# A change to a kernel

A Trainium2 kernel in raw Bass. Each change is traced through the code before it is run; then its result is given, and at the end why.

## The inputs

From the reference program:

~~~python
kernel_name = 'mk_sandwich_d1_jaxref_r8_91a45b'
~~~

The reference program's inputs, by name, type and shape:

~~~text
L0_attn_hidden_states: float32 [4, 512, 512]
L0_attn_q_codes: int32 [512, 4096]
L0_attn_q_scales: float32 [4, 4096]
L0_attn_k_codes: int32 [512, 1024]
L0_attn_k_scales: float32 [4, 1024]
L0_attn_v_codes: int32 [512, 1024]
L0_attn_v_scales: float32 [4, 1024]
L0_attn_o_codes: int32 [4096, 512]
L0_attn_o_scales: float32 [32, 512]
L0_ffn_gate_w: int32 [1376, 512]
L0_ffn_gate_s: float32 [1376]
L0_ffn_up_w: int32 [1376, 512]
L0_ffn_up_s: float32 [1376]
L0_ffn_down_w: int32 [512, 1376]
L0_ffn_down_s: float32 [512]
~~~

## The kernel

This version passes the check below. Parts that the changes do not touch are left out, as marked.

~~~python
from contextlib import ExitStack
import concourse.bass as bass
from concourse import mybir
F32 = mybir.dt.float32
F16 = mybir.dt.float16
I32 = mybir.dt.int32
ALU = mybir.AluOpType
ACT = mybir.ActivationFunctionType
AX = mybir.AxisListType.X
P = 128
NB, S, D = 4, 512, 512
NH, NKV, HD = 32, 8, 128
GS = 128
HG = NH // NKV
KT = D // P
TT = S // P
NT = NB * TT
UNITS = NKV * NB
QW, KW = HG * HD, HD
GW = QW + 2 * KW
DFF = 1376
FT = -(-DFF // P)
FLAST = DFF - (FT - 1) * P
EPS = 1e-5
X_UP = 16.0
W_UP = 1024.0
P_UP = 4096.0
O_UP = 16.0
H_DOWN = 1.0 / 16.0
QK_UP = 16.0
SCORE_SCALE = float(HD) ** -0.5 / (QK_UP * QK_UP)
MASKED = 32768.0
GROUPS = ((3,), (2,), (1, 0))
NG = len(GROUPS)
S_AT = {3: (0, 0), 2: (1, 0), 1: (2, 0), 0: (2, 256)}
T_AT = {3: (0, 0), 2: (1, 0), 1: (0, 0), 0: (0, 256)}
P_AT = {3: 0, 2: 512, 1: 896, 0: 1152}
PW = 1280
DONE = (1, 2, 4)
FULL = ((("K",), ("V",)), ((), ("Q0",)), (("Q1",), ("Q2",)), ((), ("Q3",)))
LAST = ((("Y0",), ()), (("Y1",), ("X0",)), (("Y2",), ("X1",)), (("Y3",), ("X2",)))
START = ("K", "V", "Q0", "Q1", "Q2", "Q3")
def sequence(slots):
    return tuple(x for a, b in slots for x in ("O0", "O1") + a + ("O2",) + b + ("O3",))
def pieces_before(U):
    return len(START) * (U + 1)
def outs_before(U):
    return 16 * U - 4
def act_takes(piece):
    return 1 if piece == "V" else 2
def act_before(U):
    return 11 * (U + 1)
def rope_index(V, piece):
    return 5 * V + (0 if piece == "K" else 1 + int(piece[1]))
def after(eng, sem, value):
    if isinstance(value, int) and value <= 0:
        return
    eng.wait_ge(sem, value)
def flat(ap):
    return ap.rearrange("p a w -> p (a w)")
def layer(nc, x, q_codes, q_scales, k_codes, k_scales, v_codes, v_scales, o_codes, o_scales,
          gate_t, gate_s, up_t, up_s, down_t, down_s, cos_t, sin_t, ident_in, mask_in, out):
    ctx = ExitStack()
    with ctx:
        def sem(name):
            return ctx.enter_context(nc.semaphore(name))
        def psum(name, shape):
            return ctx.enter_context(nc.psum_tensor(name, shape, F32))
        def sb(name, shape, dt, where=ctx):
            return where.enter_context(nc.sbuf_tensor(name, shape, dt))
# ... lines 71 to 73 left out
        ps_p = psum("ps_p", [P, 2, 512])
# ... lines 75 to 159 left out
        piece_dve = sem("piece_dve")
# ... lines 161 to 176 left out
        o_ps = sem("o_ps")
# ... lines 178 to 199 left out
        def _(sp):
            def load_x(b):
                sp.dma_start(xs[:, b * TT:(b + 1) * TT, :],
                             x[b].rearrange("(t p) d -> p t d", p=P)).then_inc(x_in[b], 16)
# ... lines 204 to 214 left out
            def load_o(m, buf):
                after(sp, o_cent, m - 1)
                sp.sem_inc(sp_passed)
                H = m & (NH - 1)
                sp.dma_start(o_code[:, buf, :], o_codes[bass.ds(H * P, P), :]).then_inc(o_in[buf], 16)
# ... lines 220 to 242 left out
            sp.dma_start(down_f[:, :], down_s.rearrange("(a d) -> a d", a=1).to_broadcast([P, D])).then_inc(sc_in, 16)
            def unit(U, r):
                load_w(U + 6, r % 2)
                load_o(U + 5, (r + 1) % 2)
# ... lines 247 to 249 left out
            def load_res(t):
                after(sp, m_res, t - 1)
                sp.dma_start(xres[:, t % 2, :], x[t // TT, (t % TT) * P:(t % TT + 1) * P, :]).then_inc(res_in[t % 2], 16)
            sp.wait_ge(rot_sum, 5 * UNITS)
            for t in range(TT):
                load_res(t)
# ... lines 256 to 266 left out
        def _(pool):
            pool.memset(minus_half[:, :], -0.5).then_inc(half_set, 1)
            pool.wait_ge(half_set, 1)
            def rstd_batch(b):
                pool.wait_ge(ln_ve, b + 1)
                pool.tensor_tensor(rstd[:, :], ve[:, :], minus_half[:, :], ALU.pow).then_inc(ln_rstd, 1)
            def dequant_w(n, buf):
                pool.wait_ge(w_in[buf], 96 * ((n >> 1) + 1))
                after(pool, w_lod, n)
                pool.sem_inc(pool_passed)
                pool.tensor_scalar(w_val[:, :], w_code[:, buf, :], -8.0, 1.0, ALU.add, ALU.mult).then_inc(w_cent, 1)
                pool.wait_ge(w_cent, n - KT + 1)
                pool.tensor_tensor(w_val[:, :], w_val[:, :], w_scale[:, buf, :], ALU.mult).then_inc(w_prod, 1)
            def rotate(V, vpar, piece, acted, taken):
                buf = rope_index(vpar, piece) % 2
                pool.wait_ge(piece_act, acted)
                pool.tensor_tensor(swap[:, buf, :], swap[:, buf, :], sin[:, :], ALU.mult).then_inc(sin_done, 1)
                pool.wait_ge(piece_dve, taken)
                pool.wait_ge(sin_done, rope_index(V, piece) + 1)
                pool.tensor_tensor(rot[:, buf, :], rot[:, buf, :], swap[:, buf, :], ALU.add).then_inc(rot_sum, 1)
            def normalise(n, hp):
                pool.wait_ge(inv_done, n + 1)
                pool.sem_inc(pool_passed)
                for group in GROUPS:
                    for i in group:
                        a = P_AT[i]
                        t = prob[:, hp, a:a + (i + 1) * P]
                        pool.tensor_scalar(t, t, inv_sum[:, hp, i:i + 1], P_UP, ALU.mult, ALU.mult).then_inc(norm_done, 1)
            def start_piece(j):
                if START[j] != "V":
                    rotate(0, 0, START[j], sum(map(act_takes, START[:j + 1])), j + 1)
            rstd_batch(0)
            for b in range(NB):
                pool.memset(y[:, b, :, :], 0.0).then_inc(y_zero, 1)
            rstd_batch(1)
            pool.wait_ge(table_in, 64)
            start_piece(0)
            start_piece(1)
# ... lines 305 to 311 left out
            normalise(0, 0)
            pool.wait_ge(xt_lo, NT)
            pool.dma_start(gate_w[:, :, :], gate_t.rearrange("(k p) f -> p k f", p=P)).then_inc(ffn_in, 16)
            pool.dma_start(up_w[:, :, :], up_t.rearrange("(k p) f -> p k f", p=P)).then_inc(ffn_in, 16)
            full = (FT - 1) * P
            pool.dma_start(down_w[:, 0:FT - 1, :], down_t[0:full, :].rearrange("(k p) f -> p k f", p=P)).then_inc(ffn_in, 16)
            pool.dma_start(down_w[0:FLAST, FT - 1, :], down_t[full:DFF, :]).then_inc(ffn_in, 16)
            def power(q):
                pool.wait_ge(m_ve, q + 1)
                pool.tensor_tensor(rstd[:, q % 4:q % 4 + 1], ve[:, q % 4:q % 4 + 1], minus_half[:, 0:1],
                                   ALU.pow).then_inc(m_rstd, 1)
            def unit(U, r, slots, last=False):
                taken, acted = pieces_before(U), act_before(U)
                for h in range(HG):
                    if not (last and h == HG - 1):
                        normalise(U * HG + h + 1, (h + 1) % 2)
                    for piece in slots[h][0] + slots[h][1]:
                        if piece[0] == "Y":
                            power(2 * int(piece[1]))
                            power(2 * int(piece[1]) + 1)
                        if piece[0] in "XY":
                            continue
                        taken, acted = taken + 1, acted + act_takes(piece)
                        if piece != "V":
                            rotate(U + 1, (r + 1) % 2, piece, acted, taken)
                    if h == 1 and not last:
                        dequant_w(U + 5, (r + 1) % 2)
            with pool.Fori(0, UNITS // 2 - 1) as p:
                for r in range(2):
                    unit(2 * p + r, r, FULL)
            unit(UNITS - 2, 0, FULL)
            unit(UNITS - 1, 1, LAST, last=True)
            for q in range(2 * TT, 3 * NT):
                power(q)
        @block.scalar
        def _(act):
            def w_high(n):
                act.wait_ge(w_prod, n + 1)
                act.activation(flat(w_hi[:, bass.ds(n & (2 * KT - 1), 1), :]), w_val[:, :], ACT.Copy,
                               scale=W_UP).then_inc(w_hid, 1)
            def o_centre(m, buf):
                act.wait_ge(o_in[buf], 16 * ((m >> 1) + 1))
                act.activation(flat(wo[:, bass.ds(m & (2 * HG - 1), 1), :]), o_code[:, buf, :], ACT.Copy,
                               bias=-8.0).then_inc(o_cent, 1)
            def xt_high(b):
                for t in range(b * TT, (b + 1) * TT):
                    act.wait_ge(xt_ps, t + 1)
                    act.activation(x_hi[:, :, t * P:(t + 1) * P],
                                   ps_t[:, t % 2, :].rearrange("p (k c) -> p k c", k=KT),
                                   ACT.Copy, scale=X_UP).then_inc(xt_hi, 1)
            def rope_high(V, vpar, piece):
                buf = rope_index(vpar, piece) % 2
                if piece == "K":
                    dst = k_hi[:, vpar, :]
                    after(act, s_ps, (V - 1) * HG * NG)
                else:
                    dst = q_hi[:, int(piece[1]), :]
                    after(act, s_ps, ((V - 1) * HG + int(piece[1]) + 1) * NG)
                act.wait_ge(rot_sum, rope_index(V, piece) + 1)
                act.activation(dst, rot[:, buf, :], ACT.Copy).then_inc(rot_hi, 1)
            def take(V, vpar, piece, bank, n):
                act.wait_ge(piece_ps, n + 1)
                if piece == "V":
                    after(act, ot_ps, (V - 1) * HG)
                    act.activation(v_hi[:, vpar, :], ps_p[:, bank, :], ACT.Copy,
                                   scale=1.0 / (X_UP * W_UP)).then_inc(piece_act, 1)
                else:
                    buf = rope_index(vpar, piece) % 2
                    after(act, rot_sum, rope_index(V, piece) - 1)
                    act.activation(swap[0:64, buf, :], ps_p[64:128, bank, :], ACT.Copy).then_inc(piece_act, 1)
                    act.activation(swap[64:128, buf, :], ps_p[0:64, bank, :], ACT.Copy).then_inc(piece_act, 1)
            def start_piece(j):
                take(0, 0, START[j], j % 2, j)
                if j and START[j - 1] != "V":
                    rope_high(0, 0, START[j - 1])
            def exps(n, hp):
                act.wait_ge(bias_done, n + 1)
                after(act, t_ps, (n - 1) * NG)
                for group in GROUPS:
                    for i in group:
                        bank, col = S_AT[i]
                        w = (i + 1) * P
                        act.activation(prob[:, hp, P_AT[i]:P_AT[i] + w], ps_s[:, bank, col:col + w], ACT.Exp,
                                       bias=exp_bias[:, hp, i:i + 1], scale=SCORE_SCALE,
                                       accum_out=exp_sum[:, hp, i:i + 1]).then_inc(exp_done, 1)
            def pt_high(n, g):
                act.wait_ge(t_ps, n * NG + g + 1)
                after(act, ot_ps, n)
                for i in GROUPS[g]:
                    bank, col = T_AT[i]
                    act.activation(pt_hi[:, 0:i + 1, i * P:(i + 1) * P],
                                   ps_t[:, bank, col:col + (i + 1) * P].rearrange("p (j c) -> p j c", j=i + 1),
                                   ACT.Copy).then_inc(pt_hid, 1)
            def ot_high(n, hp):
                act.wait_ge(ot_ps, n + 1)
                after(act, o_ps, (n - 1) * KT)
                act.activation(ot_hi[:, hp, :], ps_o[:, :], ACT.Copy, scale=O_UP / P_UP).then_inc(ot_hid, 1)
            def xn_high(t, bank):
                act.wait_ge(m_xt, t + 1)
                act.activation(x_hi[:, :, t * P:(t + 1) * P], bank.rearrange("p (k c) -> p k c", k=KT),
                               ACT.Copy, scale=X_UP).then_inc(m_xhi, 1)
# ... lines 413 to 432 left out
            for m in range(4):
                o_centre(m, m % 2)
            act.wait_ge(sc_in, 80)
            act.mul(gate_f[:, 0:FT - 1], gate_f[:, 0:FT - 1], 1.0 / X_UP).then_inc(sc_cv, 1)
            act.mul(gate_f[0:FLAST, FT - 1:FT], gate_f[0:FLAST, FT - 1:FT], 1.0 / X_UP).then_inc(sc_cv, 1)
            act.mul(up_f[:, 0:FT - 1], up_f[:, 0:FT - 1], H_DOWN / X_UP).then_inc(sc_cv, 1)
            act.mul(up_f[0:FLAST, FT - 1:FT], up_f[0:FLAST, FT - 1:FT], H_DOWN / X_UP).then_inc(sc_cv, 1)
            act.mul(down_f[:, :], down_f[:, :], 1.0 / H_DOWN).then_inc(sc_cv, 1)
            def unit(U, r, slots, pending, last=False):
                names = sequence(slots)
                idx, m, vpar = 0, pieces_before(U), (r + 1) % 2
                for h in range(HG):
                    n = U * HG + h
                    before, behind = slots[h]
                    if not (isinstance(n, int) and n == 0):
                        ot_high(n - 1, (h + 1) % 2)
                    pt_high(n, 0)
                    pt_high(n, 1)
                    if not (last and h == HG - 1):
                        exps(n + 1, (h + 1) % 2)
                    if pending:
                        rope_high(*pending)
                        pending = None
                    idx += 2
                    for piece in before:
                        if piece[0] in "KVQ":
                            take(U + 1, vpar, piece, idx % 2, m)
                            m = m + 1
                        idx += 1
                    pt_high(n, 2)
                    for piece in before:
                        if piece[0] in "KQ":
                            rope_high(U + 1, vpar, piece)
                    idx += 1
                    for piece in behind:
                        if piece[0] in "KVQ":
                            take(U + 1, vpar, piece, idx % 2, m)
                            m = m + 1
                        if piece[0] in "KQ":
                            pending = (U + 1, vpar, piece)
                        if piece[0] == "X":
                            xn_high(int(piece[1]), ps_p[:, idx % 2, :])
                        idx += 1
                    idx += 1
                    if h == 2 and not last:
                        act.wait_ge(piece_ps, pieces_before(U))
                        w_high(U + 5)
                    if h == 3 and not last:
                        after(act, o_ps, outs_before(U) + 4)
                        o_centre(U + 4, r % 2)
            unit(0, 0, FULL, None)
            unit(1, 1, FULL, (1, 1, "Q3"))
            with act.Fori(1, UNITS // 2 - 1) as p:
                for r in range(2):
                    unit(2 * p + r, r, FULL, (2 * p + r, r, "Q3"))
            unit(UNITS - 2, 0, FULL, (UNITS - 2, 0, "Q3"))
            unit(UNITS - 1, 1, LAST, (UNITS - 1, 1, "Q3"), last=True)
            ot_high(UNITS * HG - 1, 1)
            xn_high(TT - 1, ps_t[:, 1, :])
            act.wait_ge(sc_cv, 6)
            def hidden_high(c, f):
                j = c * FT + f
                rows = P if f < FT - 1 else FLAST
                act.wait_ge(hid_done, j + 1)
                after(act, d_ps, c * TT)
                act.activation(h_hi[0:rows, f, :], hid[0:rows, j % 2, :], ACT.Copy).then_inc(h_hid, 1)
# ... lines 499 to 512 left out
        def _(pe):
            pe.wait_ge(const_in, 16)
            def xt(b):
                for t in range(b * TT, (b + 1) * TT):
                    pe.wait_ge(ln_done, t + 1)
                    after(pe, xt_lo, t - 1)
                    for k in range(KT):
                        mm = pe.transpose(ps_t[:, t % 2, k * P:(k + 1) * P], xs[:, t, k * P:(k + 1) * P], ident[:, :])
                    mm.then_inc(xt_ps, 1)
            def project(V, piece, bank):
                a = QW if piece == "K" else int(piece[1]) * HD
                w0 = ((V >> 2) & 1) * KT
                x0 = (V & (NB - 1)) * S
                for k in range(KT):
                    wh, wl = flat(w_hi[:, bass.ds(w0 + k, 1), a:a + HD]), flat(w_lo[:, bass.ds(w0 + k, 1), a:a + HD])
                    xh, xl = x_hi[:, k, bass.ds(x0, S)], x_lo[:, k, bass.ds(x0, S)]
                    pe.matmul(ps_p[:, bank, :], wh, xh, start=(k == 0), stop=False)
                    pe.matmul(ps_p[:, bank, :], wh, xl, start=False, stop=False)
                    mm = pe.matmul(ps_p[:, bank, :], wl, xh, start=False, stop=(k == KT - 1))
                mm.then_inc(piece_ps, 1)
            def project_v(V, bank):
                w0 = ((V >> 2) & 1) * KT
                x0 = (V & (NB - 1)) * S
                a = QW + KW
                for i in range(TT):
                    o = ps_p[:, bank, i * HD:(i + 1) * HD]
                    for k in range(KT):
                        wh, wl = flat(w_hi[:, bass.ds(w0 + k, 1), a:a + HD]), flat(w_lo[:, bass.ds(w0 + k, 1), a:a + HD])
                        xh, xl = x_hi[:, k, bass.ds(x0 + i * P, P)], x_lo[:, k, bass.ds(x0 + i * P, P)]
                        pe.matmul(o, xh, wh, start=(k == 0), stop=False)
                        pe.matmul(o, xh, wl, start=False, stop=False)
                        mm = pe.matmul(o, xl, wh, start=False, stop=(k == KT - 1))
                mm.then_inc(piece_ps, 1)
            def output(U, h, hp, nt, bank):
                w = flat(wo[:, bass.ds(((U >> 2) & 1) * HG + h, 1), nt * P:(nt + 1) * P])
                pe.matmul(ps_p[:, bank, :], w, ot_hi[:, hp, :], start=True, stop=False)
                pe.matmul(ps_p[:, bank, :], w, ot_lo[:, hp, :], start=False, stop=True).then_inc(o_ps, 1)
            def scores(n, U, upar, h, g):
                if g == 0:
                    pe.wait_ge(rot_lo, rope_index(U, f"Q{h}") + 1)
                    after(pe, exp_done, n * TT)
                for i in GROUPS[g]:
                    bank, col = S_AT[i]
                    w = (i + 1) * P
                    o = ps_s[:, bank, col:col + w]
                    qh, ql = q_hi[:, h, i * P:(i + 1) * P], q_lo[:, h, i * P:(i + 1) * P]
                    pe.matmul(o, qh, k_hi[:, upar, 0:w], start=True, stop=False)
                    pe.matmul(o, qh, k_lo[:, upar, 0:w], start=False, stop=False)
                    pe.matmul(o, ql, k_hi[:, upar, 0:w], start=False, stop=False)
                    mm = pe.matmul(ps_s[:, bank, col + i * P:col + w], big_id[:, :], mask[:, :],
                                   start=False, stop=True)
                mm.then_inc(s_ps, 1)
            def transposes(n, hp, g):
                pe.wait_ge(norm_done, n * TT + DONE[g])
                after(pe, pt_lod, n * TT + DONE[0] if g == 2 else n * TT)
                for i in GROUPS[g]:
                    bank, col = T_AT[i]
                    for j in range(i + 1):
                        mm = pe.transpose(ps_t[:, bank, col + j * P:col + (j + 1) * P],
                                          prob[:, hp, P_AT[i] + j * P:P_AT[i] + (j + 1) * P], ident[:, :])
                mm.then_inc(t_ps, 1)
            def attend(n, U, upar):
                pe.wait_ge(pt_lod, (n + 1) * TT)
                pe.wait_ge(piece_dve, pieces_before(U - 1) + 2)
                after(pe, ot_lod, n)
                for j in range(TT):
                    o = ps_o[:, j * P:S]
                    vh, vl = v_hi[:, upar, j * HD:(j + 1) * HD], v_lo[:, upar, j * HD:(j + 1) * HD]
                    pe.matmul(o, vh, pt_hi[:, j, j * P:S], start=(j == 0), stop=False)
                    pe.matmul(o, vh, pt_lo[:, j, j * P:S], start=False, stop=False)
                    mm = pe.matmul(o, vl, pt_hi[:, j, j * P:S], start=False, stop=(j == TT - 1))
                mm.then_inc(ot_ps, 1)
            def turn_y(t, bank):
                for k in range(KT):
                    mm = pe.transpose(bank[:, k * P:(k + 1) * P],
                                      y[:, t // TT, k, (t % TT) * P:(t % TT + 1) * P], ident[:, :])
                mm.then_inc(y_ps, 1)
            def turn_xn(t, bank):
                pe.wait_ge(m_xn, t + 1)
                for k in range(KT):
                    mm = pe.transpose(bank[:, k * P:(k + 1) * P], xn[:, t % 2, k * P:(k + 1) * P], ident[:, :])
                mm.then_inc(m_xt, 1)
            def start_piece(j):
                after(pe, piece_dve, j - 1)
                if j == 0:
                    pe.wait_ge(w_lod, KT)
                (project_v(0, j % 2) if START[j] == "V" else project(0, START[j], j % 2))
# ... lines 600 to 610 left out
            for g in range(NG):
                scores(0, 0, 0, 0, g)
            def unit(U, r, slots, last=False, first=False):
                names = sequence(slots)
                idx = 0
                def bank_free():
                    if first and idx < 6:
                        pe.wait_ge(piece_dve, pieces_before(0) + (idx > 2))
                        return
                    ahead = (sequence(FULL)[-2:] + names)[idx]
                    if idx < 2:
                        outs, pieces = outs_before(U), pieces_before(U)
                    else:
                        outs = outs_before(U) + sum(q[0] == "O" for q in names[:idx - 1])
                        pieces = pieces_before(U) + sum(q[0] in "KVQ" for q in names[:idx - 1])
                    if ahead[0] == "O":
                        after(pe, o_add, outs)
                    elif ahead[0] == "Y":
                        pe.wait_ge(y_read, int(ahead[1]) + 1)
                    elif ahead[0] == "X":
                        pe.wait_ge(m_xlo, int(ahead[1]) + 1)
                    else:
                        pe.wait_ge(piece_dve, pieces)
                def out_tile(n, h, nt):
                    nonlocal idx
                    if not (first and h == 0):
                        bank_free()
                        pe.wait_ge(ot_lod, n)
                        if h == 0:
                            output(U - 1, HG - 1, 1, nt, idx % 2)
                        else:
                            pe.wait_ge(o_cent, U + 4)
                            output(U, h - 1, (h - 1) % 2, nt, idx % 2)
                    idx += 1
                def run(pieces):
                    nonlocal idx
                    for piece in pieces:
                        bank_free()
                        bank = ps_p[:, idx % 2, :]
                        if piece[0] == "Y":
                            turn_y(int(piece[1]), bank)
                        elif piece[0] == "X":
                            turn_xn(int(piece[1]), bank)
                        else:
                            pe.wait_ge(w_lod, U + 5)
                            (project_v(U + 1, idx % 2) if piece == "V" else project(U + 1, piece, idx % 2))
                        idx += 1
                for h in range(HG):
                    n = U * HG + h
                    more = not (last and h == HG - 1)
                    nxt = (n + 1, U, r, h + 1) if h < HG - 1 else (n + 1, U + 1, (r + 1) % 2, 0)
                    transposes(n, h % 2, 0)
                    transposes(n, h % 2, 1)
                    if more:
                        scores(*nxt, 0)
                        scores(*nxt, 1)
                    out_tile(n, h, 0)
                    if more:
                        scores(*nxt, 2)
                    out_tile(n, h, 1)
                    run(slots[h][0])
                    transposes(n, h % 2, 2)
                    out_tile(n, h, 2)
                    run(slots[h][1])
                    out_tile(n, h, 3)
                    attend(n, U, r)
            unit(0, 0, FULL, first=True)
            unit(1, 1, FULL)
            with pe.Fori(1, UNITS // 2 - 1) as p:
                for r in range(2):
                    unit(2 * p + r, r, FULL)
            unit(UNITS - 2, 0, FULL)
            unit(UNITS - 1, 1, LAST, last=True)
            outs = 4 * UNITS * HG
            pe.wait_ge(ot_lod, UNITS * HG)
            pe.wait_ge(m_xlo, 3)
            for nt in range(KT):
                pe.wait_ge(o_add, outs - 4 + max(0, nt - 1))
                output(UNITS - 1, HG - 1, 1, nt, nt % 2)
            turn_xn(TT - 1, ps_t[:, 1, :])
# ... lines 691 to 731 left out
        def _(dve):
            def w_low(n):
                dve.wait_ge(w_hid, n + 1)
                at = bass.ds(n & (2 * KT - 1), 1)
                dve.scalar_tensor_tensor(flat(w_lo[:, at, :]), w_val[:, :], W_UP, flat(w_hi[:, at, :]),
                                         ALU.mult, ALU.subtract).then_inc(w_lod, 1)
            def dequant(n):
                dve.wait_ge(w_in[n % 2], 96 * (n // 2 + 1))
                after(dve, w_lod, n)
                dve.scalar_tensor_tensor(w_val[:, :], w_code[:, n % 2, :], -8.0, w_scale[:, n % 2, :],
                                         ALU.add, ALU.mult).then_inc(w_prod, 1)
            def norm_stats(b):
# ... lines 744 to 749 left out
                dve.wait_ge(ln_stat, 2 * TT * (b + 1))
                dve.tensor_scalar(ve[:, :], mv[:, :, 1], EPS, None, ALU.add).then_inc(ln_ve, 1)
            def norm_rows(b):
                dve.wait_ge(ln_rstd, b + 1)
                for i in range(TT):
                    t = b * TT + i
                    dve.tensor_scalar(xs[:, t, :], xs[:, t, :], mv[:, i, 0:1], rstd[:, i:i + 1],
                                      ALU.subtract, ALU.mult).then_inc(ln_done, 1)
            def xt_low(b):
                for t in range(b * TT, (b + 1) * TT):
                    dve.wait_ge(xt_hi, t + 1)
                    dve.scalar_tensor_tensor(x_lo[:, :, t * P:(t + 1) * P],
                                             ps_t[:, t % 2, :].rearrange("p (k c) -> p k c", k=KT), X_UP,
                                             x_hi[:, :, t * P:(t + 1) * P], ALU.mult, ALU.subtract).then_inc(xt_lo, 1)
            def take(V, vpar, piece, bank, n, acted):
                dve.wait_ge(piece_act, acted)
                if piece == "V":
                    dve.scalar_tensor_tensor(v_lo[:, vpar, :], ps_p[:, bank, :], 1.0 / (X_UP * W_UP),
                                             v_hi[:, vpar, :], ALU.mult, ALU.subtract).then_inc(piece_dve, 1)
                else:
                    buf = rope_index(vpar, piece) % 2
                    after(dve, rot_lo, rope_index(V, piece) - 1)
                    dve.tensor_tensor(rot[:, buf, :], ps_p[:, bank, :], cos[:, :], ALU.mult).then_inc(piece_dve, 1)
            def rope_low(V, vpar, piece):
                buf = rope_index(vpar, piece) % 2
                hi, lo = (k_hi[:, vpar, :], k_lo[:, vpar, :]) if piece == "K" else \
                    (q_hi[:, int(piece[1]), :], q_lo[:, int(piece[1]), :])
                dve.wait_ge(rot_hi, rope_index(V, piece) + 1)
                dve.tensor_tensor(lo, rot[:, buf, :], hi, ALU.subtract).then_inc(rot_lo, 1)
            def start_piece(j):
                if j == 0:
                    dve.wait_ge(table_in, 64)
                take(0, 0, START[j], j % 2, j, sum(map(act_takes, START[:j + 1])))
                if j and START[j - 1] != "V":
                    rope_low(0, 0, START[j - 1])
            def add_output(U, h, nt, bank, n):
                dve.wait_ge(o_ps, n + 1)
                tile = flat(y[:, bass.ds(U & (NB - 1), 1), nt, :])
                scale = wo_scale[:, bass.ds(((U >> 2) & (NKV - 1)) * HG + h, 1), nt]
                dve.scalar_tensor_tensor(tile, ps_p[:, bank, :], scale, tile, ALU.mult, ALU.add).then_inc(o_add, 1)
            def maxima(n, hp, g):
                dve.wait_ge(s_ps, n * NG + g + 1)
                for i in GROUPS[g]:
                    bank, col = S_AT[i]
                    dve.tensor_reduce(neg_max[:, hp, i:i + 1], ps_s[:, bank, col:col + (i + 1) * P], AX, ALU.max,
                                      negate=True).then_inc(max_done, 1)
            def bias(n, hp):
                dve.wait_ge(max_done, (n + 1) * TT)
                after(dve, exp_done, (n - 1) * TT)
                dve.tensor_scalar(exp_bias[:, hp, :], neg_max[:, hp, :], SCORE_SCALE, None, ALU.mult).then_inc(bias_done, 1)
            def invert(n, hp):
                dve.wait_ge(exp_done, (n + 1) * TT)
                dve.reciprocal(inv_sum[:, hp, :], exp_sum[:, hp, :]).then_inc(inv_done, 1)
            def pt_low(n, g):
                dve.wait_ge(pt_hid, n * TT + DONE[g])
                for i in GROUPS[g]:
                    bank, col = T_AT[i]
                    dve.tensor_tensor(pt_lo[:, 0:i + 1, i * P:(i + 1) * P],
                                      ps_t[:, bank, col:col + (i + 1) * P].rearrange("p (j c) -> p j c", j=i + 1),
                                      pt_hi[:, 0:i + 1, i * P:(i + 1) * P], ALU.subtract).then_inc(pt_lod, 1)
            def ot_low(n, hp):
                dve.wait_ge(ot_hid, n + 1)
                dve.scalar_tensor_tensor(ot_lo[:, hp, :], ps_o[:, :], O_UP / P_UP, ot_hi[:, hp, :],
                                         ALU.mult, ALU.subtract).then_inc(ot_lod, 1)
# ... lines 814 to 845 left out
            def link(ins):
                step[0] += 1
                ins.then_inc(m_step, 1)
                dve.wait_ge(m_step, step[0])
            def statistics(source):
# ... lines 851 to 853 left out
                link(dve.bn_aggr(mv[:, q, :], stats[:, q, :]))
                dve.tensor_scalar(ve[:, q:q + 1], mv[:, q, 1:2], EPS, None, ALU.add).then_inc(m_ve, 1)
                return q
            def rows_of(t):
                return y[:, t // TT, :, (t % TT) * P:(t % TT + 1) * P]
            def into_rows(t, bank):
                dve.wait_ge(y_ps, t + 1)
                q = statistics(bank)
                dve.wait_ge(m_rstd, asked[0])
                dve.tensor_scalar(rows_of(t), bank.rearrange("p (k c) -> p k c", k=KT), mv[:, q, 0:1],
                                  rstd[:, q:q + 1], ALU.subtract, ALU.mult).then_inc(y_read, 1)
                dve.wait_ge(res_in[t % 2], 16 * (t // 2 + 1))
                dve.wait_ge(y_read, t + 1)
                dve.tensor_tensor(rows_of(t), rows_of(t), xres[:, t % 2, :].rearrange("p (k c) -> p k c", k=KT),
                                  ALU.add).then_inc(m_res, 1)
                dve.wait_ge(m_res, t + 1)
                return statistics(rows_of(t))
            def to_xn(t, q):
                dve.wait_ge(m_rstd, asked[0])
                after(dve, m_xt, t - 1)
                dve.tensor_scalar(xn[:, t % 2, :].rearrange("p (k c) -> p k c", k=KT), rows_of(t), mv[:, q, 0:1],
                                  rstd[:, q:q + 1], ALU.subtract, ALU.mult).then_inc(m_xn, 1)
            def xn_low(t, bank):
                dve.wait_ge(m_xhi, t + 1)
                dve.scalar_tensor_tensor(x_lo[:, :, t * P:(t + 1) * P], bank.rearrange("p (k c) -> p k c", k=KT), X_UP,
                                         x_hi[:, :, t * P:(t + 1) * P], ALU.mult, ALU.subtract).then_inc(m_xlo, 1)
            def unit(U, r, slots, pending, last=False, first=False):
                idx, m, acted, vpar = 0, pieces_before(U), act_before(U), (r + 1) % 2
                def out_tile(h, nt):
                    nonlocal idx
                    if not (first and h == 0):
                        before = outs_before(U) + h * KT + nt
                        (add_output(U, h - 1, nt, idx % 2, before) if h else
                         add_output(U - 1, HG - 1, nt, idx % 2, before))
                    idx += 1
                for h in range(HG):
                    n = U * HG + h
                    hp = (h + 1) % 2
                    before, behind = slots[h]
                    more = not (last and h == HG - 1)
                    if not (first and h == 0):
                        ot_low(n - 1, hp)
                    pt_low(n, 0)
                    pt_low(n, 1)
                    if more:
                        maxima(n + 1, hp, 0)
                        maxima(n + 1, hp, 1)
                    out_tile(h, 0)
                    if more:
                        maxima(n + 1, hp, 2)
                        bias(n + 1, hp)
                    out_tile(h, 1)
                    if more:
                        invert(n + 1, hp)
                    if pending:
                        rope_low(*pending)
                        pending = None
                    for piece in before:
                        bank = ps_p[:, idx % 2, :]
                        if piece[0] == "Y":
                            q = into_rows(int(piece[1]), bank)
                        else:
                            acted = acted + act_takes(piece)
                            take(U + 1, vpar, piece, idx % 2, m, acted)
                            m = m + 1
                        idx += 1
                    pt_low(n, 2)
                    for piece in before:
                        if piece[0] == "Y":
                            to_xn(int(piece[1]), q)
                    out_tile(h, 2)
                    for piece in before:
                        if piece[0] in "KQ":
                            rope_low(U + 1, vpar, piece)
                    for piece in behind:
                        if piece[0] == "X":
                            xn_low(int(piece[1]), ps_p[:, idx % 2, :])
                        else:
                            acted = acted + act_takes(piece)
                            take(U + 1, vpar, piece, idx % 2, m, acted)
                            m = m + 1
                            if piece != "V":
                                pending = (U + 1, vpar, piece)
                        idx += 1
                    out_tile(h, 3)
                    if h == 2 and not last:
                        w_low(U + 5)
            unit(0, 0, FULL, None, first=True)
            unit(1, 1, FULL, (1, 1, "Q3"))
            with dve.Fori(1, UNITS // 2 - 1) as p:
                for r in range(2):
                    unit(2 * p + r, r, FULL, (2 * p + r, r, "Q3"))
            unit(UNITS - 2, 0, FULL, (UNITS - 2, 0, "Q3"))
            unit(UNITS - 1, 1, LAST, (UNITS - 1, 1, "Q3"), last=True)
            ot_low(UNITS * HG - 1, 1)
            for nt in range(KT):
                add_output(UNITS - 1, HG - 1, nt, nt % 2, 4 * UNITS * HG - 4 + nt)
            def hidden_low(c, f):
                j = c * FT + f
                rows = P if f < FT - 1 else FLAST
                dve.wait_ge(h_hid, j + 1)
                dve.tensor_tensor(h_lo[0:rows, f, :], hid[0:rows, j % 2, :], h_hi[0:rows, f, :],
                                  ALU.subtract).then_inc(h_lod, 1)
# ... lines 957 to 965 left out
            for c in range(NB):
# ... lines 967 to 984 left out
                for i in range(TT):
                    t = c * TT + i
                    dve.wait_ge(d_ps, t + 1)
                    after(dve, out_dma[i], 16 * c)
                    dve.tensor_tensor(z[:, i, :], ps_p[:, t % 2, :], down_f[:, :], ALU.mult).then_inc(z_done, 1)
                    dve.wait_ge(z_done, t + 1)
                    finish(t, statistics(z[:, i, :]))
# ... lines 992 to 999 left out
def halves(a):
    import numpy as np
    r, c = a.shape
    return np.ascontiguousarray(a.reshape(r, c // HD, HD // 2, 2).transpose(0, 1, 3, 2).reshape(r, c))
def kernel(**inputs):
# ... lines 1005 to 1024 left out
    args = [nc.dram_tensor(k, v.shape, mybir.dt.from_np(v.dtype), kind="ExternalInput").ap() for k, v in arrays.items()]
    out = nc.dram_tensor("out", (NB, S, D), F32, kind="ExternalOutput").ap()
# ... lines 1027 to 1029 left out
~~~

## The check

Each version is built for the chip and then run in the instruction-level simulator with its race detector on. The run must end, and the outputs must be finite and agree with the reference within bounds. A version can fail by a data race, a semaphore race, a deadlock, NaN or inf, wrong values, a read of memory that it has not written, or a refusal by the build. The simulator fills memory that was never written with NaN and refuses most reads of bytes that still belong to an earlier tile. The race detector takes semaphore waits and drains, with what follows from them, as order. Queue order serves between TensorE's matmuls and transposes, except in the row-tile case below; on another engine it does not order a compute instruction's write after an earlier compute instruction's read, whatever the distance. It also counts as data races, when nothing orders them, two engines on one PSUM bank and 32-partition quadrant, reads included; two matmuls from different row tiles of one tiling mode into one bank and quadrant; and two Pool instructions in which different Q7 cores both read or both write the same 16 partitions, the cores being counted from each operand's start partition. A wait on an engine's compute instruction covers its earlier compute instructions. Most reads of SBUF or PSUM bytes last written under another tensor's name are refused, padding included.

## Change 1, to the kernel above

~~~diff
--- before.py
+++ after.py
@@ -37,11 +37,22 @@
 P_AT = {3: 0, 2: 512, 1: 896, 0: 1152}
 PW = 1280
 DONE = (1, 2, 4)
-FULL = ((("K",), ("V",)), ((), ("Q0",)), (("Q1",), ("Q2",)), ((), ("Q3",)))
-LAST = ((("Y0",), ()), (("Y1",), ("X0",)), (("Y2",), ("X1",)), (("Y3",), ("X2",)))
+FULL = (("K",), ("V", "Q0"), ("Q1",), ("Q2", "Q3"))
+LAST = (("Y0",), ("X0", "Y1"), ("X1", "Y2"), ("X2", "Y3"))
 START = ("K", "V", "Q0", "Q1", "Q2", "Q3")
 def sequence(slots):
-    return tuple(x for a, b in slots for x in ("O0", "O1") + a + ("O2",) + b + ("O3",))
+    return tuple(x for pieces in slots for x in ("O0", "O1", "O2") + pieces + ("O3",))
+def made(U, r, h, slots, back=0):
+    if h < back:
+        U, r, h, slots = U - 1, 1 - r, h + HG, FULL
+    names, result = sequence(slots), []
+    for piece in slots[h - back]:
+        if piece[0] in "KVQ":
+            at = names.index(piece)
+            upto = [name for name in names[:at + 1] if name[0] in "KVQ"]
+            result.append((U + 1, 1 - r, piece, at % 2, pieces_before(U) + len(upto),
+                           act_before(U) + sum(map(act_takes, upto))))
+    return result
 def pieces_before(U):
     return len(START) * (U + 1)
 def outs_before(U):
@@ -320,23 +331,23 @@
                 pool.wait_ge(m_ve, q + 1)
                 pool.tensor_tensor(rstd[:, q % 4:q % 4 + 1], ve[:, q % 4:q % 4 + 1], minus_half[:, 0:1],
                                    ALU.pow).then_inc(m_rstd, 1)
-            def unit(U, r, slots, last=False):
-                taken, acted = pieces_before(U), act_before(U)
+            def unit(U, r, slots, last=False, first=False):
                 for h in range(HG):
+                    if not (first and h == 0):
+                        for V, vpar, piece, bank, taken, acted in made(U, r, h, slots, 1):
+                            if piece != "V":
+                                rotate(V, vpar, piece, acted, taken)
                     if not (last and h == HG - 1):
                         normalise(U * HG + h + 1, (h + 1) % 2)
-                    for piece in slots[h][0] + slots[h][1]:
+                    for piece in slots[h]:
                         if piece[0] == "Y":
                             power(2 * int(piece[1]))
                             power(2 * int(piece[1]) + 1)
-                        if piece[0] in "XY":
-                            continue
-                        taken, acted = taken + 1, acted + act_takes(piece)
-                        if piece != "V":
-                            rotate(U + 1, (r + 1) % 2, piece, acted, taken)
                     if h == 1 and not last:
                         dequant_w(U + 5, (r + 1) % 2)
-            with pool.Fori(0, UNITS // 2 - 1) as p:
+            unit(0, 0, FULL, first=True)
+            unit(1, 1, FULL)
+            with pool.Fori(1, UNITS // 2 - 1) as p:
                 for r in range(2):
                     unit(2 * p + r, r, FULL)
             unit(UNITS - 2, 0, FULL)
@@ -438,56 +449,37 @@
             act.mul(up_f[:, 0:FT - 1], up_f[:, 0:FT - 1], H_DOWN / X_UP).then_inc(sc_cv, 1)
             act.mul(up_f[0:FLAST, FT - 1:FT], up_f[0:FLAST, FT - 1:FT], H_DOWN / X_UP).then_inc(sc_cv, 1)
             act.mul(down_f[:, :], down_f[:, :], 1.0 / H_DOWN).then_inc(sc_cv, 1)
-            def unit(U, r, slots, pending, last=False):
-                names = sequence(slots)
-                idx, m, vpar = 0, pieces_before(U), (r + 1) % 2
+            def unit(U, r, slots, last=False, first=False):
                 for h in range(HG):
                     n = U * HG + h
-                    before, behind = slots[h]
-                    if not (isinstance(n, int) and n == 0):
-                        ot_high(n - 1, (h + 1) % 2)
+                    if h == 3 and not last:
+                        after(act, o_ps, outs_before(U) + 4)
+                        o_centre(U + 4, r % 2)
                     pt_high(n, 0)
-                    pt_high(n, 1)
-                    if not (last and h == HG - 1):
-                        exps(n + 1, (h + 1) % 2)
-                    if pending:
-                        rope_high(*pending)
-                        pending = None
-                    idx += 2
-                    for piece in before:
-                        if piece[0] in "KVQ":
-                            take(U + 1, vpar, piece, idx % 2, m)
-                            m = m + 1
-                        idx += 1
-                    pt_high(n, 2)
-                    for piece in before:
-                        if piece[0] in "KQ":
-                            rope_high(U + 1, vpar, piece)
-                    idx += 1
-                    for piece in behind:
-                        if piece[0] in "KVQ":
-                            take(U + 1, vpar, piece, idx % 2, m)
-                            m = m + 1
-                        if piece[0] in "KQ":
-                            pending = (U + 1, vpar, piece)
-                        if piece[0] == "X":
-                            xn_high(int(piece[1]), ps_p[:, idx % 2, :])
-                        idx += 1
-                    idx += 1
                     if h == 2 and not last:
                         act.wait_ge(piece_ps, pieces_before(U))
                         w_high(U + 5)
-                    if h == 3 and not last:
-                        after(act, o_ps, outs_before(U) + 4)
-                        o_centre(U + 4, r % 2)
-            unit(0, 0, FULL, None)
-            unit(1, 1, FULL, (1, 1, "Q3"))
+                    pt_high(n, 1)
+                    pt_high(n, 2)
+                    if not (first and h == 0):
+                        for V, vpar, piece, bank, taken, acted in made(U, r, h, slots, 1):
+                            if piece != "V":
+                                rope_high(V, vpar, piece)
+                    if not (last and h == HG - 1):
+                        exps(n + 1, (h + 1) % 2)
+                    for V, vpar, piece, bank, taken, acted in made(U, r, h, slots):
+                        take(V, vpar, piece, bank, taken - 1)
+                    for piece in slots[h]:
+                        if piece[0] == "X":
+                            xn_high(int(piece[1]), ps_p[:, sequence(slots).index(piece) % 2, :])
+                    ot_high(n, h % 2)
+            unit(0, 0, FULL, first=True)
+            unit(1, 1, FULL)
             with act.Fori(1, UNITS // 2 - 1) as p:
                 for r in range(2):
-                    unit(2 * p + r, r, FULL, (2 * p + r, r, "Q3"))
-            unit(UNITS - 2, 0, FULL, (UNITS - 2, 0, "Q3"))
-            unit(UNITS - 1, 1, LAST, (UNITS - 1, 1, "Q3"), last=True)
-            ot_high(UNITS * HG - 1, 1)
+                    unit(2 * p + r, r, FULL)
+            unit(UNITS - 2, 0, FULL)
+            unit(UNITS - 1, 1, LAST, last=True)
             xn_high(TT - 1, ps_t[:, 1, :])
             act.wait_ge(sc_cv, 6)
             def hidden_high(c, f):
@@ -615,7 +607,6 @@
                 idx = 0
                 def bank_free():
                     if first and idx < 6:
-                        pe.wait_ge(piece_dve, pieces_before(0) + (idx > 2))
                         return
                     ahead = (sequence(FULL)[-2:] + names)[idx]
                     if idx < 2:
@@ -642,9 +633,23 @@
                             pe.wait_ge(o_cent, U + 4)
                             output(U, h - 1, (h - 1) % 2, nt, idx % 2)
                     idx += 1
-                def run(pieces):
-                    nonlocal idx
-                    for piece in pieces:
+                for h in range(HG):
+                    n = U * HG + h
+                    more = not (last and h == HG - 1)
+                    nxt = (n + 1, U, r, h + 1) if h < HG - 1 else (n + 1, U + 1, (r + 1) % 2, 0)
+                    if more:
+                        scores(*nxt, 0)
+                    transposes(n, h % 2, 0)
+                    transposes(n, h % 2, 1)
+                    if more:
+                        scores(*nxt, 1)
+                    out_tile(n, h, 0)
+                    out_tile(n, h, 1)
+                    if more:
+                        scores(*nxt, 2)
+                    transposes(n, h % 2, 2)
+                    out_tile(n, h, 2)
+                    for piece in slots[h]:
                         bank_free()
                         bank = ps_p[:, idx % 2, :]
                         if piece[0] == "Y":
@@ -655,23 +660,6 @@
                             pe.wait_ge(w_lod, U + 5)
                             (project_v(U + 1, idx % 2) if piece == "V" else project(U + 1, piece, idx % 2))
                         idx += 1
-                for h in range(HG):
-                    n = U * HG + h
-                    more = not (last and h == HG - 1)
-                    nxt = (n + 1, U, r, h + 1) if h < HG - 1 else (n + 1, U + 1, (r + 1) % 2, 0)
-                    transposes(n, h % 2, 0)
-                    transposes(n, h % 2, 1)
-                    if more:
-                        scores(*nxt, 0)
-                        scores(*nxt, 1)
-                    out_tile(n, h, 0)
-                    if more:
-                        scores(*nxt, 2)
-                    out_tile(n, h, 1)
-                    run(slots[h][0])
-                    transposes(n, h % 2, 2)
-                    out_tile(n, h, 2)
-                    run(slots[h][1])
                     out_tile(n, h, 3)
                     attend(n, U, r)
             unit(0, 0, FULL, first=True)
@@ -761,7 +749,7 @@
                     dve.scalar_tensor_tensor(x_lo[:, :, t * P:(t + 1) * P],
                                              ps_t[:, t % 2, :].rearrange("p (k c) -> p k c", k=KT), X_UP,
                                              x_hi[:, :, t * P:(t + 1) * P], ALU.mult, ALU.subtract).then_inc(xt_lo, 1)
-            def take(V, vpar, piece, bank, n, acted):
+            def take(V, vpar, piece, bank, acted):
                 dve.wait_ge(piece_act, acted)
                 if piece == "V":
                     dve.scalar_tensor_tensor(v_lo[:, vpar, :], ps_p[:, bank, :], 1.0 / (X_UP * W_UP),
@@ -779,7 +767,7 @@
             def start_piece(j):
                 if j == 0:
                     dve.wait_ge(table_in, 64)
-                take(0, 0, START[j], j % 2, j, sum(map(act_takes, START[:j + 1])))
+                take(0, 0, START[j], j % 2, sum(map(act_takes, START[:j + 1])))
                 if j and START[j - 1] != "V":
                     rope_low(0, 0, START[j - 1])
             def add_output(U, h, nt, bank, n):
@@ -877,75 +865,63 @@
                 dve.wait_ge(m_xhi, t + 1)
                 dve.scalar_tensor_tensor(x_lo[:, :, t * P:(t + 1) * P], bank.rearrange("p (k c) -> p k c", k=KT), X_UP,
                                          x_hi[:, :, t * P:(t + 1) * P], ALU.mult, ALU.subtract).then_inc(m_xlo, 1)
-            def unit(U, r, slots, pending, last=False, first=False):
-                idx, m, acted, vpar = 0, pieces_before(U), act_before(U), (r + 1) % 2
+            def unit(U, r, slots, last=False, first=False):
+                names = sequence(slots)
                 def out_tile(h, nt):
-                    nonlocal idx
-                    if not (first and h == 0):
-                        before = outs_before(U) + h * KT + nt
-                        (add_output(U, h - 1, nt, idx % 2, before) if h else
-                         add_output(U - 1, HG - 1, nt, idx % 2, before))
-                    idx += 1
+                    at = [i for i, name in enumerate(names) if name == f"O{nt}"][h]
+                    before = outs_before(U) + h * KT + nt
+                    if h:
+                        add_output(U, h - 1, nt, at % 2, before)
+                    elif not first:
+                        add_output(U - 1, HG - 1, nt, at % 2, before)
                 for h in range(HG):
                     n = U * HG + h
                     hp = (h + 1) % 2
-                    before, behind = slots[h]
                     more = not (last and h == HG - 1)
-                    if not (first and h == 0):
-                        ot_low(n - 1, hp)
-                    pt_low(n, 0)
-                    pt_low(n, 1)
+                    taken_now = made(U, r, h, slots)
+                    early = taken_now[:-1] if len(slots[h]) == 2 and not last else []
                     if more:
                         maxima(n + 1, hp, 0)
+                    pt_low(n, 0)
+                    out_tile(h, 0)
+                    out_tile(h, 1)
+                    if more:
                         maxima(n + 1, hp, 1)
-                    out_tile(h, 0)
-                    if more:
                         maxima(n + 1, hp, 2)
                         bias(n + 1, hp)
-                    out_tile(h, 1)
+                    out_tile(h, 2)
+                    pt_low(n, 1)
+                    pt_low(n, 2)
+                    if not (first and h == 0):
+                        for V, vpar, piece, bank, taken, acted in made(U, r, h, slots, 1):
+                            if piece != "V":
+                                rope_low(V, vpar, piece)
                     if more:
                         invert(n + 1, hp)
-                    if pending:
-                        rope_low(*pending)
-                        pending = None
-                    for piece in before:
-                        bank = ps_p[:, idx % 2, :]
+                    if h == 3 and not last:
+                        w_low(U + 5)
+                    for V, vpar, piece, bank, taken, acted in early:
+                        take(V, vpar, piece, bank, acted)
+                    for piece in slots[h]:
                         if piece[0] == "Y":
-                            q = into_rows(int(piece[1]), bank)
-                        else:
-                            acted = acted + act_takes(piece)
-                            take(U + 1, vpar, piece, idx % 2, m, acted)
-                            m = m + 1
-                        idx += 1
-                    pt_low(n, 2)
-                    for piece in before:
+                            q = into_rows(int(piece[1]), ps_p[:, names.index(piece) % 2, :])
+                    out_tile(h, 3)
+                    for V, vpar, piece, bank, taken, acted in taken_now[len(early):]:
+                        take(V, vpar, piece, bank, acted)
+                    for piece in slots[h]:
+                        if piece[0] == "X":
+                            xn_low(int(piece[1]), ps_p[:, names.index(piece) % 2, :])
+                    for piece in slots[h]:
                         if piece[0] == "Y":
                             to_xn(int(piece[1]), q)
-                    out_tile(h, 2)
-                    for piece in before:
-                        if piece[0] in "KQ":
-                            rope_low(U + 1, vpar, piece)
-                    for piece in behind:
-                        if piece[0] == "X":
-                            xn_low(int(piece[1]), ps_p[:, idx % 2, :])
-                        else:
-                            acted = acted + act_takes(piece)
-                            take(U + 1, vpar, piece, idx % 2, m, acted)
-                            m = m + 1
-                            if piece != "V":
-                                pending = (U + 1, vpar, piece)
-                        idx += 1
-                    out_tile(h, 3)
-                    if h == 2 and not last:
-                        w_low(U + 5)
-            unit(0, 0, FULL, None, first=True)
-            unit(1, 1, FULL, (1, 1, "Q3"))
+                    ot_low(n, h % 2)
+            unit(0, 0, FULL, first=True)
+            unit(1, 1, FULL)
             with dve.Fori(1, UNITS // 2 - 1) as p:
                 for r in range(2):
-                    unit(2 * p + r, r, FULL, (2 * p + r, r, "Q3"))
-            unit(UNITS - 2, 0, FULL, (UNITS - 2, 0, "Q3"))
-            unit(UNITS - 1, 1, LAST, (UNITS - 1, 1, "Q3"), last=True)
-            ot_low(UNITS * HG - 1, 1)
+                    unit(2 * p + r, r, FULL)
+            unit(UNITS - 2, 0, FULL)
+            unit(UNITS - 1, 1, LAST, last=True)
             for nt in range(KT):
                 add_output(UNITS - 1, HG - 1, nt, nt % 2, 4 * UNITS * HG - 4 + nt)
             def hidden_low(c, f):
~~~

### Trace

1. The diff in order.
 - `FULL`, `LAST`, `sequence` become flat: each head runs O0 O1 O2, its pieces, O3; this sets the `ps_p` bank by position.
 - `made` is new: it recomputes bank and counts for `piece_dve` and `piece_act`.
 - Pool: `rotate` moves one head later, before `normalise`.
 - ACT: `unit` is reordered (`o_centre`, `w_high`, `rope_high`, `exps`, `take`, `xn_high`); `ot_high(n)` moves to the head's end.
 - PE: `bank_free` loses its `piece_dve` wait for `first and idx < 6`; scores, transposes and out tiles are reordered.
 - DVE: `take` loses parameter `n`; `unit` is reordered; `w_low` goes to h == 3; `early` takes; `xn_low` and `to_xn` follow `out_tile(h, 3)`.

2. Positions in `FULL`. h0: O0 0, O1 1, O2 2, K 3, O3 4. h1: 5, 6, 7, V 8, Q0 9, O3 10. h2: 11, 12, 13, Q1 14, O3 15. h3: 16, 17, 18, Q2 19, Q3 20, O3 21. That is 22, even, so parity carries into the next unit. `made(U, r, 0, slots, 1)` becomes (U-1, 1-r, h 4, FULL), giving slots[3] = Q2, Q3 with V = U and vpar = r. For Q2: `taken` = 6U + 5, which agrees with `pieces_before(U-1)` = 6U.

3. Does the removed `piece_dve` wait leave bank 1 open? K of unit 0 at idx 3 writes bank 1, last held by START Q3. Before it PE runs `transposes(0, 0, 2)`, whose `after(pe, pt_lod, ...)` is pt_lod >= 1. `pt_low(0, 0)` stands in DVE's unit 0, behind every start take, so Q3's bank is read. O0 of h1 at idx 5 reuses K's bank: `pe.wait_ge(ot_lod, n)` with n = 1 needs `ot_low(0, 0)`, which DVE issues after `take` of K. Both are covered.

4. Later banks in unit 0: idx 6 computes outs = -4 + 4 = 0, no wait, and O3 of h0 was never issued; bank 0 last held START Q2, covered as in step 3. idx 10 (O3, bank 0) waits for V: piece_dve >= 6 + 2 = 8. DVE's `early` is [V] in h1, taken before `out_tile(h, 3)`, so PE is released. idx 21 (O3, bank 1) waits for Q2, again in `early`. idx 11 waits for Q0 (9), taken after O3 of h1, which PE has already issued.

5. Rope buffers. In h3 ACT takes Q3 (index 5V + 4) after rot_sum >= 5V + 3, meaning K, Q0, Q1; Pool rotates Q1 at the start of h3. DVE's `take` needs rot_lo >= 5V + 3, and `rope_low` of Q1 comes earlier in h3. K of the next V has index 5V and needs rot_sum 5V - 1, so Q2 of V - 1 rotated, done at h0. PE `scores` for Q2 at h1 needs rot_lo >= 5U + 4, given by `rope_low` in h0. Q0 of the next unit, needed at h3, is lowered in h2. These are consistent.

6. Weights. Pool's `dequant_w(U + 5)` runs in h1, ACT's `w_high` in h2, DVE's `w_low` in h3, bringing w_lod to U + 6. In unit U + 1 PE asks for U + 6. Met. ACT's `pt_high(n, 1)` stands behind `w_high`, whose w_prod comes from Pool in the previous head, which needs only `inv_done` of that head.

7. Score and transpose order. PE: scores g0, T0, T1, scores g1, O0, O1, scores g2, T2, O2. T2 needs `pt_low(n, 0)`, which DVE issues after maxima g0. ACT's `pt_high(n, 2)` precedes `exps`; T2 does not depend on `exps(n + 1)`. `ot_high(n)` waits for `attend(n)` behind O3; `attend` needs pt_lod (n + 1) * 4, all issued earlier in DVE's head. In FULL units this moves.

8. `ot_hi` slot n % 2: `after(act, o_ps, (n - 1) * KT)` means the outputs of head n - 2 are complete, as those counts reach 4(n - 1). The slot is free.

9. The last unit, U = 31, uses `LAST`. Positions: h0: 0, 1, 2, Y0 3, O3 4. h1: O0 5, O1 6, O2 7, X0 8, Y1 9, O3 10. Is O3's bank released? `bank_free` at idx 10 takes `ahead` = names[8] = "X0" and runs `pe.wait_ge(m_xlo, int(ahead[1]) + 1)`, i.e. m_xlo >= 1, before `output`. X0 sits in bank 8 % 2 = 0, as does O3.

10. Who raises m_xlo? Only `xn_low`. On DVE in h1 of the last unit, `early` is [] since `last` holds, and `taken_now` is [] as LAST has no K, V or Q. DVE runs `into_rows(1, ...)`, then `out_tile(h, 3)`, and only after it `xn_low(0, ...)`.

11. Can `out_tile(1, 3)` pass without O3? `before` = outs_before(31) + 1 * 4 + 3 = 492 + 7 = 499, so `add_output` waits o_ps >= 500. PE has by then issued 492 outputs before the unit, 4 in h0 and O0, O1, O2 of h1: 499. The 500th is O3 at idx 10, which waits on m_xlo. DVE holds `xn_low(0)` behind that same wait. Each blocks the other; no other engine increments o_ps or m_xlo.

12. Is this point reached? Y1 at idx 9 waits for O2 (o_add), which DVE adds earlier. X0 needs m_xn >= 1, given by `to_xn(0)` at the end of h0. Pool's `power(2)` and `power(3)` follow `normalise`, whose `inv_done` comes before `into_rows`. Y0 at idx 3 in h0 waits on names[1] = O1 and O3 at idx 4 on names[2] = O2, fine. `statistics` is partly left out, but it lies before the cycle and cannot raise m_xlo ahead of `xn_low`.

13. Remaining: h2 has the same shape in different banks (X1 14, Y2 15, O3 16 waits on X1), and h3 too (X2 20, O3 22). The final outputs wait o_add >= 508, which would cover Y3 in bank 1 through DVE order.

14. Weighing: no earlier race was found through the FULL units; the removed wait is covered by pt_lod and ot_lod. The cycle in the last unit is independent of schedule: PE waits for m_xlo 1, DVE waits for o_ps 500, then ACT and Pool starve. The forecast is a deadlock in head 1 of unit 31.

Verdict before the run: it deadlocks (chance of passing: 3 in 100).

### Result

The version deadlocked.

~~~text
DeadlockException: Deadlock detected!
simulate(): machine quiescent with 16 timeline(s) still parked — deadlock:
  Core 0: DVE waits for PE, PE waits for DVE.
  The program has branches, so an instruction said to be still to come may never run.
  Core 0: DVE is stuck at I-8740 (Te
~~~

## Trying a fix

Steps 9 to 11 found it. The message's two-way wait fits them: likely DVE at `o_ps` 500 and PE at `m_xlo` 1; the DVE instruction's name is cut at "Te". Heads 2 and 3 repeat it with X1 and X2, so `xn_low` must precede `out_tile(h, 3)`.

~~~diff
--- before.py
+++ after.py
@@ -906,10 +906,10 @@
                         if piece[0] == "Y":
                             q = into_rows(int(piece[1]), ps_p[:, names.index(piece) % 2, :])
+                    for piece in slots[h]:
+                        if piece[0] == "X":
+                            xn_low(int(piece[1]), ps_p[:, names.index(piece) % 2, :])
                     out_tile(h, 3)
                     for V, vpar, piece, bank, taken, acted in taken_now[len(early):]:
                         take(V, vpar, piece, bank, acted)
-                    for piece in slots[h]:
-                        if piece[0] == "X":
-                            xn_low(int(piece[1]), ps_p[:, names.index(piece) % 2, :])
                     for piece in slots[h]:
                         if piece[0] == "Y":
~~~

`xn_low` needs `m_xhi`; ACT's `xn_high` needs `m_xt`, which PE raises before Y and O3. Each `m_xlo` wait can therefore end before O3 is issued, in heads 1 to 3. `FULL` has no X piece, so its order and every count stay the same. The remaining risk is a hidden race in the last unit or in left-out lines, where `xres` or `xn` may share storage; no printed line shows one. Chance of passing: 84 in 100.

The patched version passed the check.

The run confirms that the `xn_low` move ends the deadlock and that the simulator reports no second fault; the patched version was not run on a chip. The patch cures the cycle and adds no wait. It gives up only the `LAST` placement of `xn_low` behind `out_tile(h, 3)`; the `FULL` order is unchanged. The one moved loop also mends heads 2 and 3, so no other printed place needs it.

## Why change 1 failed

The rule comes from the code: a bank's reader must precede, on its own queue, any wait for the output that replaces it. Before the change, `LAST` put O2 two positions ahead of O3 in head 1, so O3 did not wait on X0, and `xn_low` ran before `out_tile(h, 3)` anyway.

A chip would hang too: both semaphore waits are unsatisfiable, which the Trainium skill's page "Debugging Trainium Hangs" lists as a cause of hangs. That is not run.

The trace in hindsight. The forecast before the first run was right, and by the real cause. Steps 9 to 11 decided it; their positions and counts recount correctly.

Step 13 is false in "in different banks": X1 14, Y2 15, O3 16 fall in banks 0, 1, 0, exactly as X0 8, Y1 9, O3 10 do. Step 6 is false in "which needs only `inv_done` of that head": `dequant_w` also waits on `w_in`, `w_lod` and `w_cent`, and the `rotate` ahead of it waits on `piece_act`, `piece_dve` and `sin_done`.

Step 12 leaned on `statistics`, partly left out, without harm. The passing run of the patched version settles that no second fault the checker reports stood in the `FULL` units or behind the removed `piece_dve` wait.

To carry over. When a schedule change moves pieces between output tiles, take each shared bank's reuse wait on the producer and confirm that the consumer's queue issues the releasing read before it waits for the reusing write, in the special last unit as well as the steady one.
